# Repacking the late SBUF buffers: the FFN result aliased onto the scaling buffer, the residual slots laid out by halves, and residual prefetch moved half a step earlier

A Trainium2 kernel in raw Bass, reviewed for correctness before it was run.

## The reference

~~~python
import numpy as np
import jax
import jax.numpy as jnp
def _softmax(x, axis=-1):
    return jax.nn.softmax(x, axis=axis)
def _gelu(x):
    return jax.nn.gelu(x, approximate=True)
def _silu(x):
    return jax.nn.silu(x)
def _sigmoid(x):
    return jax.nn.sigmoid(x)
def _layernorm(x, axis=-1, eps=1e-05):
    m = jnp.mean(x, axis=axis, keepdims=True)
    v = jnp.var(x, axis=axis, keepdims=True)
    return (x - m) / jnp.sqrt(v + eps)
def _scatter_add(tgt, idx, src, axis=0):
    return tgt.at[idx].add(src)
def _segment_sum(src, seg, n):
    return jax.ops.segment_sum(src, seg, n)
kernel_name = 'mk_adaln_ffn_d1_seqx_r2_b68b1d'
def setup_inputs(seed: int=0):
    np.random.seed(seed)
    _w = jnp.asarray
    def _rec_inputs():
        import jax
        import jax.numpy as jnp
        _rk = jax.random.key(seed)
        x = -0.0002928 + 1 * jax.random.normal(jax.random.fold_in(_rk, 1), (8, 1024, 512), jnp.float32)
        _lenS = 1024 - jax.random.randint(jax.random.fold_in(_rk, 7), (8,), 0, max(1, 1024 // 4) + 1, jnp.int32)
        _lenS2 = 1024 - jax.random.randint(jax.random.fold_in(_rk, 8), (8,), 0, max(1, 1024 // 4) + 1, jnp.int32)
        cond_1024 = -0.00356592 + 0.997978 * jax.random.normal(jax.random.fold_in(_rk, 11), (8, 512), jnp.float32)
        return (x, cond_1024)
    x, cond_1024 = _rec_inputs()
    def _L0_cond_setup():
        import jax, jax.numpy as jnp
        import numpy as np
        B, T, D = (128, 32, 512)
        ADA, INTER, RANK = (512, 512, 8)
        LN_EPS = 1e-05
        def _layernorm(x, g, b):
            mu = jnp.mean(x, axis=-1, keepdims=True)
            var = jnp.var(x, axis=-1, keepdims=True)
            return (x - mu) * jax.lax.rsqrt(var + LN_EPS) * g + b
        key = jax.random.key(seed)
        ks = jax.random.split(key, 9)
        return {'x': jax.random.normal(ks[0], (B, T, D), dtype=jnp.float32), 'ada_emb': jax.random.normal(ks[1], (B, ADA), dtype=jnp.float32), 'base_layer': jax.random.normal(ks[2], (D, D), dtype=jnp.float32), 'w1': jax.random.normal(ks[3], (ADA, INTER), dtype=jnp.float32) * 0.02, 'b1': jnp.zeros((INTER,), dtype=jnp.float32), 'w2': jax.random.normal(ks[4], (INTER, 2 * D * RANK), dtype=jnp.float32) * 0.02, 'b2': jnp.zeros((2 * D * RANK,), dtype=jnp.float32), 'ln_g': jnp.ones((ADA,), dtype=jnp.float32), 'ln_b': jnp.zeros((ADA,), dtype=jnp.float32)}
    _L0_cond_all = _L0_cond_setup()
    _L0_cond_in = {k: v for k, v in _L0_cond_all.items() if k in ('base_layer', 'w1', 'b1', 'w2', 'b2', 'ln_g', 'ln_b')}
    del _L0_cond_all
    def _L0_ffn_setup():
        import jax, jax.numpy as jnp
        import numpy as np
        FP8_MAX = 448.0
        def quant_fp8(x):
            amax = jnp.max(jnp.abs(x)).astype(jnp.float32)
            scale = jnp.minimum(FP8_MAX / jnp.maximum(amax, 1e-12), FP8_MAX)
            x_fp8 = jnp.clip(x * scale, -FP8_MAX, FP8_MAX).astype(jnp.float8_e4m3fn)
            return (x_fp8, 1.0 / scale)
        key = jax.random.key(seed)
        k1, k2, k3 = jax.random.split(key, 3)
        B, S, IN, OUT = (4, 4096, 512, 512)
        input = jax.random.normal(k1, (B, S, IN), dtype=jnp.float32)
        bound = 1.0 / np.sqrt(IN)
        weight = jax.random.uniform(k2, (OUT, IN), dtype=jnp.float32, minval=-bound, maxval=bound)
        bias = jax.random.uniform(k3, (OUT,), dtype=jnp.float32, minval=-bound, maxval=bound)
        return {'input': input, 'weight': weight, 'bias': bias}
    _L0_ffn_all = _L0_ffn_setup()
    _L0_ffn_in = {k: v for k, v in _L0_ffn_all.items() if k in ('weight', 'bias')}
    del _L0_ffn_all
    return {'x': x, 'cond_1024': cond_1024, 'L0_cond_base_layer': _L0_cond_in['base_layer'], 'L0_cond_w1': _L0_cond_in['w1'], 'L0_cond_b1': _L0_cond_in['b1'], 'L0_cond_w2': _L0_cond_in['w2'], 'L0_cond_b2': _L0_cond_in['b2'], 'L0_cond_ln_g': _L0_cond_in['ln_g'], 'L0_cond_ln_b': _L0_cond_in['ln_b'], 'L0_ffn_weight': _L0_ffn_in['weight'], 'L0_ffn_bias': _L0_ffn_in['bias']}
def reference(x, cond_1024, L0_cond_base_layer, L0_cond_w1, L0_cond_b1, L0_cond_w2, L0_cond_b2, L0_cond_ln_g, L0_cond_ln_b, L0_ffn_weight, L0_ffn_bias):
    import jax
    import jax.numpy as jnp
    def _L0_cond_ref(x, ada_emb, base_layer, w1, b1, w2, b2, ln_g, ln_b):
        import jax, jax.numpy as jnp
        import numpy as np
        B, T, D = (128, 32, 512)
        ADA, INTER, RANK = (512, 512, 8)
        LN_EPS = 1e-05
        def _layernorm(x, g, b):
            mu = jnp.mean(x, axis=-1, keepdims=True)
            var = jnp.var(x, axis=-1, keepdims=True)
            return (x - mu) * jax.lax.rsqrt(var + LN_EPS) * g + b
        b, t, d = x.shape
        ae = _layernorm(ada_emb, ln_g, ln_b)
        h = jax.nn.gelu(ae @ w1 + b1, approximate=False)
        xw = h @ w2 + b2
        x_a, x_b = jnp.split(xw, 2, axis=-1)
        x_a = x_a.reshape(b, d, RANK)
        x_b = x_b.reshape(b, d, RANK)
        layer = base_layer[None, :, :] + jnp.einsum('bdr,bkr->bdk', x_a, x_b)
        out = jnp.einsum('btc,bco->bto', x, layer)
        return x + out
    def _L0_ffn_ref(input, weight, bias):
        import jax, jax.numpy as jnp
        import numpy as np
        FP8_MAX = 448.0
        def quant_fp8(x):
            amax = jnp.max(jnp.abs(x)).astype(jnp.float32)
            scale = jnp.minimum(FP8_MAX / jnp.maximum(amax, 1e-12), FP8_MAX)
            x_fp8 = jnp.clip(x * scale, -FP8_MAX, FP8_MAX).astype(jnp.float8_e4m3fn)
            return (x_fp8, 1.0 / scale)
        prev_shape = input.shape
        x2d = input.reshape(-1, weight.shape[1])
        w_fp8, w_scale = quant_fp8(weight)
        x_fp8, x_scale = quant_fp8(x2d)
        acc = jnp.matmul(x_fp8.astype(jnp.float32), w_fp8.astype(jnp.float32).T)
        out2d = (acc * (x_scale * w_scale) + bias).astype(jnp.bfloat16)
        out = out2d.reshape(*prev_shape[:-1], weight.shape[0]).astype(input.dtype)
        return out
    x = x + _L0_ffn_ref(_L0_cond_ref(x, cond_1024, L0_cond_base_layer, L0_cond_w1, L0_cond_b1, L0_cond_w2, L0_cond_b2, L0_cond_ln_g, L0_cond_ln_b), L0_ffn_weight, L0_ffn_bias)
    return x
_drawn_inputs = setup_inputs
def setup_inputs(seed=0):
    import zlib
    import numpy as np
    out = dict(_drawn_inputs(seed))
    spreads = {'L0_cond_b1': (0.0, 0.1),
     'L0_cond_b2': (0.0, 0.1),
     'L0_cond_ln_g': (1.0, 0.2),
     'L0_cond_ln_b': (0.0, 0.385)}
    factors = {'L0_ffn_bias': 29.165}
    for name, (base, spread) in spreads.items():
        noise = np.random.default_rng([zlib.crc32(name.encode()), seed]).standard_normal(out[name].shape)
        drawn = base * np.exp(spread * noise) if base else spread * noise
        out[name] = jnp.asarray(drawn.astype(out[name].dtype))
    for name, factor in factors.items():
        out[name] = (out[name] * factor).astype(out[name].dtype)
    return out
~~~

## The kernel before

This version passed the check below.

~~~python
import concourse.bass as bass
from concourse import mybir
from contextlib import ExitStack
B, T, D = 8, 1024, 512
RANK = 8
P = 128
KC = D // P
N = 512
HALVES = T // N
CHUNK = KC * N
SIDES = 2
SLICES = SIDES * RANK
BR = B * RANK
QUAD = 32
PER_STACK = QUAD // RANK
STACKS = B // PER_STACK
LN_EPS = 1e-5
FP8_MAX = 448.0
HALF_STEP = 8.0
KEEP_MASK = -16
TO_SMALLEST_STEP = 1.5 * 2.0 ** (23 - 9)
def adaln_ffn(nc, x, cond, base, w1, b1, w2, b2, ln_g, ln_b, w, bias, out):
    f32, f32r, bf16, i16 = mybir.dt.float32, mybir.dt.float32r, mybir.dt.bfloat16, mybir.dt.int16
    ALU, ACT, AX = mybir.AluOpType, mybir.ActivationFunctionType, mybir.AxisListType
    LAST = B - 1
    ctx = ExitStack()
    with ctx:
        def sb(name, shape, dt, scope=ctx):
            return scope.enter_context(nc.sbuf_tensor(name, shape, dt))
        def sem(name):
            return ctx.enter_context(nc.semaphore(name))
        y = sb("y", [P, B, KC, T], f32)
        w_q = sb("w_q", [P, KC, D], bf16)
        ident = sb("ident", [P, P], f32)
        ones_row = sb("ones_row", [1, P], f32)
        rank_mask = sb("rank_mask", [P, B], f32)
        b1_col = sb("b1_col", [P, KC], f32)
        g_col = sb("g_col", [P, KC], f32)
        lb_col = sb("lb_col", [P, KC], f32)
        bias_col = sb("bias_col", [P, KC], f32)
        tile_max = sb("tile_max", [P, 2 * B * HALVES], f32)
        part_max = sb("part_max", [P, 1], f32)
        w_part_max = sb("w_part_max", [P, 1], f32)
        w_max = sb("w_max", [P, 1], f32)
        all_max = sb("all_max", [1, 1], f32)
        sc = sb("sc", [P, 10], f32)
        w_scale, w_unscale, y_scale, unscale = (sc[:, n:n + 1] for n in (2, 3, 6, 8))
        w1_sb = y[:, LAST, 0:2, :].rearrange("p a (k n) -> p (a k) n", n=D)
        cond_sb = y[0:B, LAST, 2, 0:D]
        early = ExitStack()
        with early:
            h_spread = sb("h_spread", [P, KC, RANK, P], f32r, early)
            b2_sb = sb("b2_sb", [RANK, SIDES, D], f32, early)
            spread_b2 = sb("spread_b2", [RANK, P // RANK, RANK], f32, early)
            spread_rows = sb("spread_rows", [P, STACKS, P // QUAD, QUAD], f32, early)
            ae = sb("ae", [B, D], f32, early)
            bands = sb("bands", [P, P // QUAD, STACKS, PER_STACK], f32, early)
            ln_stats = sb("ln_stats", [B, nc.vector.BN_STATS_DIM], f32, early)
            ln_mv = sb("ln_mv", [B, nc.vector.BN_AGGR_DIM], f32, early)
            ln_s = sb("ln_s", [B, 3], f32, early)
            ae_t = sb("ae_t", [P, KC, B], f32, early)
            h_t = sb("h_t", [P, KC, B], f32, early)
            h_hi = sb("h_hi", [P, KC, B], f32r, early)
        mid = ExitStack()
        with mid:
            layer_hi = sb("layer_hi", [P, KC, D], f32r, mid)
            layer_lo = sb("layer_lo", [P, KC, D], f32r, mid)
            layer_sum = [sb(f"layer_sum{g}", [P, KC, D // 2], f32, mid) for g in range(2)]
            products = layer_sum[0][:, :, :].rearrange("p (s a) n -> p s (a n)", s=SIDES)
            base_sb = sb("base_sb", [P, KC, D], f32, mid)
            a_stack = sb("a_stack", [P, STACKS, D], f32r, mid)
            b_stack = sb("b_stack", [P, STACKS, D], f32r, mid)
            a_own = sb("a_own", [P, D], f32r, mid)
            part_hi = [sb(f"part_hi{n}", [P, KC, N], f32r, mid) for n in range(2)]
            part_lo = [sb(f"part_lo{n}", [P, KC, N], f32r, mid) for n in range(2)]
        late = ExitStack()
        with late:
            scaled = sb("scaled", [P, 2, T], f32, late)
            resid1b = sb("resid1b", [P, 2, T], f32, late)
            resid0 = sb("resid0", [P, KC, T], f32, late)
            resid1a = sb("resid1a", [P, 2, T], f32, late)
            head = sb("head", [P, N], f32, late)
            y_q = [sb(f"y_q{n}", [P, KC, T], bf16, late) for n in range(2)]
            pattern = sb("pattern", [P, 2, 2 * T], i16, late)
            ffn = [sb(f"ffn{j}", [P, T], bf16, late) for j in range(KC)]
        ps = ctx.enter_context(nc.psum_tensor("ps", [P, 8, N], f32))
        ps_t, ps_h = ps[:, 0, :], ps[:, 1, :]
        PRODUCT_BANK = 4
        FACTOR_BANK = (6, 2)
        ps_bcast, ps_row = ps[:, 4, 0:1], ps[0:1, 4, P:2 * P]
        small_in = sem("small_in")
        w1_in = sem("w1_in")
        b2_in = sem("b2_in")
        base_in = sem("base_in")
        w_in = sem("w_in")
        w2_in = [sem(f"w2_in{n}") for n in range(4)]
        x_in = [sem(f"x_in{n}") for n in range(2)]
        x0_in = sem("x0_in")
        resid_in = [sem(f"resid_in{n}") for n in range(2)]
        consts = sem("consts")
        spread_steps = sem("spread_steps")
        own = sem("own")
        ln_var = sem("ln_var")
        ln_std = sem("ln_std")
        ae_ready = sem("ae_ready")
        ae_moved = sem("ae_moved")
        ae_t_ready = sem("ae_t_ready")
        h_sum = sem("h_sum")
        h_ready = sem("h_ready")
        spread_ready = sem("spread_ready")
        w2_hi = sem("w2_hi")
        w2_lo = sem("w2_lo")
        w2_used = sem("w2_used")
        product_kept = sem("product_kept")
        factor_mm = sem("factor_mm")
        stack_hi = sem("stack_hi")
        stack_lo = sem("stack_lo")
        spread_zero = sem("spread_zero")
        head_kept = sem("head_kept")
        base_ready = sem("base_ready")
        own_ready = sem("own_ready")
        layer_mm = sem("layer_mm")
        layer_summed = sem("layer_summed")
        layer_hi_ready = sem("layer_hi_ready")
        layer_lo_ready = sem("layer_lo_ready")
        x_hi = sem("x_hi")
        x_lo = sem("x_lo")
        y_mm = sem("y_mm")
        y_kept = sem("y_kept")
        y_maxed = sem("y_maxed")
        wait_carrier = sem("wait_carrier")
        w_part_ready = sem("w_part_ready")
        w_max_ready = sem("w_max_ready")
        w_steps = sem("w_steps")
        w_q_ready = sem("w_q_ready")
        max_steps = sem("max_steps")
        part_max_ready = sem("part_max_ready")
        max_row = sem("max_row")
        all_max_ready = sem("all_max_ready")
        max_bcast = sem("max_bcast")
        scale_ready = sem("scale_ready")
        unscale_ready = sem("unscale_ready")
        y_scaled = sem("y_scaled")
        q_rounded = sem("q_rounded")
        q_cut = sem("q_cut")
        q_ready = sem("q_ready")
        ffn_mm = sem("ffn_mm")
        ffn_ready = sem("ffn_ready")
        added = sem("added")
        stored = sem("stored")
        def high_half(ap):
            return ap.bitcast(i16).rearrange("p k (n two) -> p k n two", two=2)[:, :, :, 1]
        def w2_slice(n):
            return y[:, n // 2, 2 * (n % 2):2 * (n % 2) + 2, :].rearrange("p a (k n) -> p (a k) n", n=N)
        def w2_half(i, n, j):
            return y[:, 2 * i + n // 2, 2 * (n % 2) + j, :].rearrange("p (k n) -> p k n", n=N) if isinstance(i, int) \
                else y[:, bass.ds(2 * i + n // 2, 1), 2 * (n % 2) + j, :].rearrange("p a (k n) -> p (a k) n", n=N)
        w_stage = y[:, LAST, 0:2, :]
        w_pattern = y[:, LAST, 2:3, :].rearrange("p a n -> p (a n)").bitcast(i16).rearrange("p (k n) -> p k n", k=2)
        def resid(t, h):
            if isinstance(t, int) and t < 3:
                return (y[:, LAST, 2 * h:2 * h + 2, :], resid0[:, 2 * h:2 * h + 2, :],
                        (resid1a, resid1b)[h][:, :, :])[t]
            return y[:, t - 3, 2 * h:2 * h + 2, :]
        block = ctx.enter_context(nc.Block())
        @block.sync
        def _(sp):
            for dst, src in ((cond_sb, cond), (g_col[:, :], ln_g), (lb_col[:, :], ln_b),
                             (b1_col[:, :], b1), (bias_col[:, :], bias)):
                sp.dma_start(dst, src).then_inc(small_in, 16)
            sp.dma_start(w1_sb, w1).then_inc(w1_in, 16)
            sp.dma_start(b2_sb[:, :, :], b2).then_inc(b2_in, 16)
            for n in range(4):
                sp.dma_start(w2_slice(n), w2[n]).then_inc(w2_in[n], 16)
            for n in range(4, SLICES):
                sp.wait_ge(w2_in[n % 4], 16 * (n // 4))
                if n == SLICES - 2:
                    sp.wait_ge(spread_ready, 1)
                sp.dma_start(w2_slice(n), w2[n]).then_inc(w2_in[n % 4], 16)
            sp.wait_ge(w2_lo, 4)
            sp.dma_start(y[:, 0, :, 0:N], x[0, :, :, 0:N]).then_inc(x_in[0], 16)
            sp.dma_start(base_sb[:, :, :], base).then_inc(base_in, 16)
            sp.dma_start(y[:, 0, :, N:T], x[0, :, :, N:T]).then_inc(x0_in, 16)
            def load_x(b, par, before):
                sp.wait_ge(w2_hi, 4 * b + 4)
                sp.wait_ge(w2_lo, 4 * b + 4)
                if before is not None:
                    sp.wait_ge(x_in[par], before)
                sp.dma_start(y[:, b, :, :], x[b]).then_inc(x_in[par], 16)
            load_x(1, 1, None)
            sp.wait_ge(w2_hi, 2 * SLICES)
            sp.wait_ge(w2_lo, 2 * SLICES)
            sp.dma_start(w_stage, w).then_inc(w_in, 16)
            for b in range(2, B):
                if b == LAST:
                    sp.wait_ge(w_q_ready, 1)
                load_x(b, b % 2, 16 * (b // 2))
            sp.wait_ge(layer_hi_ready, 2 * B)
            sp.wait_ge(layer_lo_ready, 2 * B)
            for h in range(2):
                sp.dma_start(resid(1, h), x[0, :, 2 * h:2 * h + 2, :]).then_inc(resid_in[1], 16)
            sp.dma_start(resid(2, 0), x[1, :, 0:2, :]).then_inc(resid_in[0], 16)
            sp.wait_ge(y_mm, 4 * B)
            sp.dma_start(resid(2, 1), x[1, :, 2:4, :]).then_inc(resid_in[0], 16)
            def load_resid(t):
                for h in range(2):
                    sp.wait_ge(q_rounded, KC * (t - 2) + 2 * h + 2)
                    if h == 0:
                        sp.wait_ge(resid_in[t % 2], 16 * (t - 2 + t % 2))
                    sp.dma_start(resid(t, h), x[t - 1, :, 2 * h:2 * h + 2, :]).then_inc(resid_in[t % 2], 16)
            for t in range(B):
                if 3 <= t + 3 < B:
                    load_resid(t + 3)
                for h in range(2):
                    if t < B - 1:
                        sp.wait_ge(added, 4 * t + 2 * h + 2)
                        sp.dma_start(out[t - 1 if t else LAST, :, 2 * h:2 * h + 2, :], resid(t, h)).then_inc(stored, 16)
            for j in range(KC):
                sp.wait_ge(added, 4 * LAST + j + 1)
                sp.dma_start(out[LAST - 1, :, j, :], resid(LAST, j // 2)[:, j % 2, :]).then_inc(stored, 16)
            sp.wait_ge(stored, 16 * (2 * (B - 1) + KC))
        @block.gpsimd
        def _(pool):
            pool.memset(ident[:, :], 0.0).then_inc(consts, 1)
            pool.memset(ones_row[:, :], 1.0).then_inc(consts, 1)
            pool.memset(bands[:, :, :, :], 1.0).then_inc(consts, 1)
            pool.memset(spread_b2[:, :, :], 0.0).then_inc(spread_steps, 1)
            pool.memset(spread_rows[:, :, :, :], 0.0).then_inc(spread_steps, 1)
            pool.wait_ge(consts, 3)
            pool.affine_select(out=ident[:, :], in_=ident[:, :], compare_op=ALU.not_equal, fill=1.0, base=0,
                               pattern=[[-1, P]], channel_multiplier=1).then_inc(consts, 1)
            pool.memset(h_spread[:, :, :, :].bitcast(f32), 0.0).then_inc(spread_zero, 1)
            pool.affine_select(out=bands[:, :, :, :], in_=bands[:, :, :, :], compare_op=ALU.is_ge, fill=0.0,
                               base=0, pattern=[[-QUAD, P // QUAD], [0, STACKS], [-RANK, PER_STACK]],
                               channel_multiplier=1).then_inc(consts, 1)
            pool.wait_ge(consts, 5)
            pool.affine_select(out=bands[:, :, :, :], in_=bands[:, :, :, :], compare_op=ALU.is_ge, fill=0.0,
                               base=RANK - 1, pattern=[[QUAD, P // QUAD], [0, STACKS], [RANK, PER_STACK]],
                               channel_multiplier=-1).then_inc(consts, 1)
            pool.wait_ge(spread_steps, 2)
            pool.affine_select(out=spread_b2[:, :, :], in_=spread_b2[:, :, :], compare_op=ALU.not_equal, fill=1.0,
                               base=0, pattern=[[0, P // RANK], [-1, RANK]], channel_multiplier=1)\
                .then_inc(spread_steps, 1)
            for part in range(2):
                pool.wait_ge(spread_steps, 3 + part)
                pool.affine_select(out=spread_rows[:, :, :, :], in_=spread_rows[:, :, :, :],
                                   compare_op=ALU.not_equal, fill=1.0, base=-BR * part,
                                   pattern=[[-QUAD, STACKS], [0, P // QUAD], [-1, QUAD]], channel_multiplier=1)\
                    .then_inc(spread_steps, 1)
            pool.wait_ge(w_part_ready, 1)
            pool.partition_all_reduce(w_max[:, :], w_part_max[:, :], P, bass.bass_isa.ReduceOp.max)\
                .then_inc(w_max_ready, 1)
        @block.scalar
        def _(act):
            act.wait_ge(ln_var, 1)
            act.activation(ln_s[:, 1:2], ln_s[:, 0:1], ACT.Sqrt).then_inc(ln_std, 1)
            def split_w2(i, n):
                act.wait_ge(w2_in[n], 16 * i + 16)
                for j in range(2):
                    if not (isinstance(i, int) and i == 0 and n < 2):
                        act.wait_ge(w2_used, 8 * i + 2 * n + j - 3)
                    act.activation(part_hi[n % 2][:, 2 * j:2 * j + 2, :], w2_half(i, n, j), ACT.Copy).then_inc(w2_hi, 1)
            for n in range(2):
                split_w2(0, n)
            for m in range(KC):
                act.wait_ge(h_sum, KC)
                act.activation(h_t[:, m, :], ps_h[:, B * m:B * (m + 1)], ACT.Gelu,
                               bias=b1_col[:, m:m + 1]).then_inc(h_ready, 1)
            def keep_product(s):
                act.wait_ge(w2_used, 2 * RANK * (s + 1))
                act.activation(products[:, s, :], ps[:, PRODUCT_BANK + s, :], ACT.Copy).then_inc(product_kept, 1)
            def split_x(b, h, par):
                if isinstance(b, int) and b == 0:
                    act.wait_ge(w2_used, 2 * (SLICES - 1 + h))
                else:
                    act.wait_ge(y_mm, 4 * b + 2 * h - 2)
                if isinstance(b, int) and b == 0 and h == 1:
                    act.wait_ge(x0_in, 16)
                else:
                    act.wait_ge(x_in[par], 16 * ((b + 2 - par) // 2) if isinstance(b, int) else 8 * (b - par) + 16)
                act.activation(part_hi[h][:, :, :], y[:, b, :, N * h:N * (h + 1)], ACT.Copy).then_inc(x_hi, 1)
            def keep_y(b, h, g, first_bank, waited=False):
                if not waited:
                    act.wait_ge(y_mm, 4 * b + 2 * h + g + 1)
                    if not isinstance(b, int):
                        act.sem_inc(wait_carrier, 1)
                bank = first_bank + 2 * g
                act.activation(y[:, b, 2 * g:2 * g + 2, N * h:N * (h + 1)], ps[:, bank:bank + 2, :],
                               ACT.Copy).then_inc(y_kept, 1)
            def split_layer(b, g):
                act.wait_ge(layer_summed, 2 * b + g + 1)
                if not (isinstance(b, int) and b == 0):
                    act.wait_ge(y_mm, 4 * b - 1 + g)
                act.activation(layer_hi[:, :, D // 2 * g:D // 2 * (g + 1)], layer_sum[g][:, :, :],
                               ACT.Copy).then_inc(layer_hi_ready, 1)
            def batch(b, par):
                split_x(b, 1, par)
                keep_y(b, 0, 0, 4 * par)
                split_x(b + 1, 0, 1 - par)
                keep_y(b, 0, 1, 4 * par, waited=True)
                for g in range(2):
                    split_layer(b + 1, g)
                    keep_y(b, 1, g, 4 * par, waited=True)
            for n in range(2, 4):
                split_w2(0, n)
            with act.Fori(1, 3) as i:
                for n in range(4):
                    split_w2(i, n)
            keep_product(0)
            split_w2(3, 0)
            act.wait_ge(factor_mm, STACKS)
            act.activation(a_stack[:, :, :], ps[:, FACTOR_BANK[0]:FACTOR_BANK[0] + STACKS, :], ACT.Copy)\
                .then_inc(stack_hi, 1)
            for n in range(1, 4):
                split_w2(3, n)
            split_x(0, 0, 0)
            keep_product(1)
            for s in range(STACKS):
                act.wait_ge(factor_mm, STACKS + s + 1)
                act.activation(b_stack[:, s, :], ps[:, FACTOR_BANK[1] + s, :], ACT.Copy).then_inc(stack_hi, 1)
            for g in range(2):
                split_layer(0, g)
            batch(0, 0)
            with act.Fori(0, (B - 2) // 2) as i:
                batch(2 * i + 1, 1)
                batch(2 * i + 2, 0)
            split_x(LAST, 1, 1)
            act.wait_ge(y_maxed, 4 * LAST + 1)
            act.activation(head[:, :], ps[:, 4, :], ACT.Copy).then_inc(head_kept, 1)
            def scale_y(t, h):
                act.activation(y[:, t - 1, 2 * h:2 * h + 2, :], y[:, t - 1, 2 * h:2 * h + 2, :], ACT.Copy,
                               scale=y_scale).then_inc(y_scaled, 1)
            def finish_ffn(t, j):
                act.wait_ge(ffn_mm, (1, 3, 3, 4)[j] if isinstance(t, int) and t == 0 else 4 * t + j + 1)
                if not (isinstance(t, int) and t == 0):
                    act.wait_ge(added, 4 * t + j - 3)
                act.activation(ffn[j][:, :], ps[:, 2 * j:2 * j + 2, :].rearrange("p a n -> p (a n)"), ACT.Identity,
                               bias=bias_col[:, j:j + 1], scale=unscale).then_inc(ffn_ready, 1)
            def second(t, last=False):
                for h in range(2):
                    finish_ffn(t, 2 * h)
                    finish_ffn(t, 2 * h + 1)
                    if not last:
                        scale_y(t + 2, h)
            act.wait_ge(scale_ready, 1)
            act.wait_ge(head_kept, 1)
            act.wait_ge(y_kept, 4 * LAST)
            for c in range(KC):
                if c >= 2:
                    act.wait_ge(q_rounded, c - 1)
                act.activation(scaled[:, c % 2, 0:N], head[:, :] if c == 0 else ps[:, 4 + c, :], ACT.Copy,
                               scale=y_scale).then_inc(y_scaled, 1)
                act.activation(scaled[:, c % 2, N:T], ps[:, c, :], ACT.Copy, scale=y_scale).then_inc(y_scaled, 1)
            for h in range(2):
                scale_y(1, h)
            act.wait_ge(unscale_ready, 1)
            second(0)
            with act.Fori(1, B - 2) as t:
                second(t)
            second(B - 2, last=True)
            second(LAST, last=True)
        @block.vector
        def _(dve):
            count = [0]
            def then(instruction):
                count[0] += 1
                instruction.then_inc(own, 1)
                dve.wait_ge(own, count[0])
            dve.wait_ge(small_in, 16 * 5)
            then(dve.bn_stats(out=ln_stats[:, :], in_=cond_sb))
            then(dve.bn_aggr(out=ln_mv[:, :], in_=ln_stats[:, :]))
            dve.tensor_scalar(ln_s[:, 0:1], ln_mv[:, 1:2], LN_EPS, None, ALU.add).then_inc(ln_var, 1)
            dve.wait_ge(ln_std, 1)
            then(dve.reciprocal(ln_s[:, 2:3], ln_s[:, 1:2]))
            dve.tensor_scalar(ae[:, :], cond_sb, ln_mv[:, 0:1], ln_s[:, 2:3], ALU.subtract, ALU.mult)\
                .then_inc(ae_ready, 1)
            for k in range(KC):
                dve.wait_ge(ae_moved, KC)
                dve.tensor_scalar(ae_t[:, k, :], ps_t[:, B * k:B * (k + 1)], g_col[:, k:k + 1], lb_col[:, k:k + 1],
                                  ALU.mult, ALU.add).then_inc(ae_t_ready, 1)
            def split_w2(i, n):
                for j in range(2):
                    dve.wait_ge(w2_hi, 8 * i + 2 * n + j + 1)
                    dve.tensor_tensor(part_lo[n % 2][:, 2 * j:2 * j + 2, :], w2_half(i, n, j),
                                      part_hi[n % 2][:, 2 * j:2 * j + 2, :].bitcast(f32), ALU.subtract)\
                        .then_inc(w2_lo, 1)
            split_w2(0, 0)
            dve.wait_ge(h_ready, KC)
            then(dve.tensor_copy(h_hi[:, :, :], h_t[:, :, :]))
            dve.wait_ge(spread_zero, 1)
            for r in range(RANK):
                dve.tensor_copy(h_spread[:, :, r, r:BR:RANK], h_hi[:, :, :].bitcast(f32))
                last = dve.tensor_tensor(h_spread[:, :, r, BR + r:P:RANK], h_t[:, :, :], h_hi[:, :, :].bitcast(f32),
                                         ALU.subtract)
            last.then_inc(spread_ready, 1)
            dve.wait_ge(consts, 6)
            dve.tensor_reduce(rank_mask[:, :], bands[:, :, :, :].rearrange("p q s n -> p (s n) q"), AX.X, ALU.add)\
                .then_inc(own, 1)
            count[0] += 1
            def stack_low(stack, s, bank, first, rows):
                at = stack[first:first + rows, s, :]
                return dve.tensor_tensor(at, ps[first:first + rows, bank, :], at.bitcast(f32), ALU.subtract)
            def own_rows(b):
                stack = a_stack[:, b // PER_STACK, :] if isinstance(b, int) else \
                    a_stack[:, bass.ds(b // PER_STACK, 1), :].rearrange("p a n -> p (a n)")
                dve.tensor_scalar(a_own[:, :], stack.bitcast(f32), rank_mask[:, b:b + 1] if isinstance(b, int)
                                  else rank_mask[:, bass.ds(b, 1)], None, ALU.mult).then_inc(own_ready, 1)
            def split_x(b, h):
                dve.wait_ge(x_hi, 2 * b + h + 1)
                dve.tensor_tensor(part_lo[h][:, :, :], y[:, b, :, N * h:N * (h + 1)],
                                  part_hi[h][:, :, :].bitcast(f32), ALU.subtract).then_inc(x_lo, 1)
            def sum_layer(b, first_bank):
                for g in range(2):
                    dve.wait_ge(layer_mm, 2 * b + g + 1)
                    if not (isinstance(b, int) and b == 0):
                        dve.wait_ge(layer_hi_ready, 2 * b + g - 1)
                    bank = first_bank + 2 * g
                    dve.tensor_tensor(layer_sum[g][:, :, :], ps[:, bank:bank + 2, :].rearrange("p a (c n) -> p (a c) n", c=2),
                                      base_sb[:, :, D // 2 * g:D // 2 * (g + 1)],
                                      ALU.add).then_inc(layer_summed, 1)
            def split_layer(b, g):
                dve.wait_ge(layer_hi_ready, 2 * b + g + 1)
                dve.tensor_tensor(layer_lo[:, :, D // 2 * g:D // 2 * (g + 1)], layer_sum[g][:, :, :],
                                  layer_hi[:, :, D // 2 * g:D // 2 * (g + 1)].bitcast(f32), ALU.subtract)\
                    .then_inc(layer_lo_ready, 1)
            def max_y(b, h, g):
                if isinstance(b, int) and b == LAST:
                    dve.wait_ge(y_mm, 4 * b + 2 * h + g + 1)
                    bank = 4 * (1 - h) + 2 * g
                    src = ps[:, bank:bank + 2, :]
                else:
                    dve.wait_ge(y_kept, 4 * b + 2 * h + g + 1)
                    src = y[:, b, 2 * g:2 * g + 2, N * h:N * (h + 1)]
                at = 4 * b + 2 * h + g
                dve.tensor_reduce(tile_max[:, at:at + 1] if isinstance(b, int) else tile_max[:, bass.ds(at, 1)],
                                  src, AX.XY, ALU.max,
                                  apply_absolute_value=True).then_inc(y_maxed, 1)
            def batch(b, par, last=False):
                if not last:
                    own_rows(b + 1)
                split_x(b, 1)
                for g in range(2):
                    max_y(b, 0, g)
                if not last:
                    sum_layer(b + 1, 4 * (1 - par))
                    split_x(b + 1, 0)
                for g in range(2):
                    if not last:
                        split_layer(b + 1, g)
                    max_y(b, 1, g)
            for n in range(1, 4):
                split_w2(0, n)
            with dve.Fori(1, 3) as i:
                for n in range(4):
                    split_w2(i, n)
            split_w2(3, 0)
            dve.wait_ge(stack_hi, 1)
            for q in (1, 3):
                last = stack_low(a_stack, slice(0, STACKS), slice(FACTOR_BANK[0], FACTOR_BANK[0] + STACKS), QUAD * q, QUAD)
            then(last)
            own_rows(0)
            for n in range(1, 4):
                split_w2(3, n)
            dve.wait_ge(base_in, 16)
            for k in range(KC):
                last = dve.tensor_tensor(base_sb[:, k, P * k:P * (k + 1)], base_sb[:, k, P * k:P * (k + 1)],
                                         ident[:, :], ALU.add)
            last.then_inc(base_ready, 1)
            split_x(0, 0)
            for s in range(STACKS):
                dve.wait_ge(stack_hi, 1 + s + 1)
                stack_low(b_stack, s, FACTOR_BANK[1] + s, 2 * QUAD, 2 * QUAD).then_inc(stack_lo, 1)
            dve.wait_ge(base_ready, 1)
            sum_layer(0, 4)
            for g in range(2):
                split_layer(0, g)
            batch(0, 0)
            step = [0]
            def w_then(instruction):
                step[0] += 1
                instruction.then_inc(w_steps, 1)
                dve.wait_ge(w_steps, step[0])
            dve.wait_ge(w_in, 16)
            dve.tensor_reduce(w_part_max[:, :], w_stage, AX.XY, ALU.max, apply_absolute_value=True)\
                .then_inc(w_part_ready, 1)
            dve.wait_ge(w_max_ready, 1)
            w_then(dve.tensor_scalar(sc[:, 0:1], w_max[:, :], 1e-12, None, ALU.max))
            w_then(dve.reciprocal(sc[:, 1:2], sc[:, 0:1]))
            w_then(dve.tensor_scalar(w_scale, sc[:, 1:2], FP8_MAX, FP8_MAX, ALU.mult, ALU.min))
            w_then(dve.reciprocal(w_unscale, w_scale))
            w_then(dve.tensor_scalar(w_stage, w_stage, w_scale, None, ALU.mult))
            w_then(dve.tensor_scalar(w_pattern, high_half(w_stage), HALF_STEP, None, ALU.add))
            w_then(dve.tensor_scalar(w_pattern, w_pattern, KEEP_MASK, None, ALU.bitwise_and))
            dve.tensor_scalar(w_q[:, :, :].rearrange("p (a k) n -> p a (k n)", a=2), w_pattern.bitcast(bf16),
                              TO_SMALLEST_STEP, TO_SMALLEST_STEP, ALU.add, ALU.subtract).then_inc(w_q_ready, 1)
            with dve.Fori(0, (B - 2) // 2) as i:
                batch(2 * i + 1, 1)
                batch(2 * i + 2, 0)
            batch(LAST, LAST % 2, last=True)
            dve.wait_ge(y_maxed, 4 * B)
            dve.tensor_reduce(part_max[:, :], tile_max[:, :], AX.X, ALU.max).then_inc(part_max_ready, 1)
            dve.wait_ge(max_row, 1)
            dve.tensor_reduce(all_max[:, :], ps_row, AX.X, ALU.max).then_inc(all_max_ready, 1)
            dve.wait_ge(max_bcast, 1)
            dve.tensor_scalar(sc[:, 4:5], ps_bcast, 1e-12, None, ALU.max).then_inc(max_steps, 1)
            dve.wait_ge(max_steps, 1)
            dve.reciprocal(sc[:, 5:6], sc[:, 4:5]).then_inc(max_steps, 1)
            dve.wait_ge(max_steps, 2)
            dve.tensor_scalar(y_scale, sc[:, 5:6], FP8_MAX, FP8_MAX, ALU.mult, ALU.min).then_inc(scale_ready, 1)
            dve.wait_ge(scale_ready, 1)
            dve.reciprocal(sc[:, 7:8], y_scale).then_inc(max_steps, 1)
            dve.wait_ge(max_steps, 3)
            dve.tensor_scalar(unscale, sc[:, 7:8], w_unscale, None, ALU.mult).then_inc(unscale_ready, 1)
            def round_up(t, h):
                dve.wait_ge(q_ready, KC * t - KC + 2 * h + 2)
                dve.wait_ge(y_scaled, 2 * KC + 2 * (t - 1) + h + 1)
                dve.tensor_scalar(pattern[:, h, :].rearrange("p (k n) -> p k n", k=2),
                                  high_half(y[:, t - 1, 2 * h:2 * h + 2, :]), HALF_STEP, None,
                                  ALU.add).then_inc(q_rounded, 2)
            def cut(t, h):
                dve.wait_ge(q_rounded, KC * t + 2 * h + 2)
                dve.tensor_scalar(pattern[:, h, :], pattern[:, h, :], KEEP_MASK, None, ALU.bitwise_and)\
                    .then_inc(q_cut, 2)
            def small_steps(t, h, par):
                dve.wait_ge(q_cut, KC * t + 2 * h + 2)
                if h == 0 and not (isinstance(t, int) and t < 2):
                    dve.wait_ge(ffn_mm, 4 * t - 4)
                dve.tensor_scalar(y_q[par][:, 2 * h:2 * h + 2, :].rearrange("p k n -> p (k n)"),
                                  pattern[:, h, :].bitcast(bf16), TO_SMALLEST_STEP, TO_SMALLEST_STEP,
                                  ALU.add, ALU.subtract).then_inc(q_ready, 2)
            def add_x(t, j, par):
                if j == 0 and not (isinstance(t, int) and t == 0):
                    dve.wait_ge(resid_in[par], 16 * (t + par))
                dve.wait_ge(ffn_ready, 4 * t + j + 1)
                at = resid(t, j // 2)[:, j % 2, :]
                dve.tensor_tensor(at, at, ffn[j][:, :], ALU.add).then_inc(added, 1)
            def second(t, par, last=False):
                if not last:
                    for step_of in (round_up, cut):
                        for h in range(2):
                            step_of(t + 1, h)
                    for h in range(2):
                        small_steps(t + 1, h, 1 - par)
                for j in range(KC):
                    add_x(t, j, par)
            def piece(c):
                return pattern[:, c // 2, T * (c % 2):T * (c % 2 + 1)]
            def round_up_chunk(c):
                dve.wait_ge(y_scaled, 2 * c + 2)
                dve.tensor_scalar(piece(c).rearrange("p (a n) -> p a n", a=1),
                                  high_half(scaled[:, c % 2:c % 2 + 1, :]), HALF_STEP, None, ALU.add)\
                    .then_inc(q_rounded, 1)
            def cut_chunk(c):
                dve.wait_ge(q_rounded, c + 1)
                dve.tensor_scalar(piece(c), piece(c), KEEP_MASK, None, ALU.bitwise_and).then_inc(q_cut, 1)
            def small_steps_chunk(c):
                dve.wait_ge(q_cut, c + 1)
                dve.tensor_scalar(y_q[0][:, c, :], piece(c).bitcast(bf16), TO_SMALLEST_STEP, TO_SMALLEST_STEP,
                                  ALU.add, ALU.subtract).then_inc(q_ready, 1)
            round_up_chunk(0)
            cut_chunk(0)
            for c in range(1, KC):
                round_up_chunk(c)
                small_steps_chunk(c - 1)
                cut_chunk(c)
            small_steps_chunk(KC - 1)
            second(0, 0)
            second(1, 1)
            second(2, 0)
            with dve.Fori(0, (B - 4) // 2) as i:
                second(2 * i + 3, 1)
                second(2 * i + 4, 0)
            second(LAST, LAST % 2, last=True)
        @block.tensor
        def _(pe):
            pe.wait_ge(consts, 6)
            pe.wait_ge(ae_ready, 1)
            for k in range(KC):
                pe.matmul(ps_t[:, B * k:B * (k + 1)], ae[:, P * k:P * (k + 1)], ident[0:B, 0:B],
                          start=True, stop=True).then_inc(ae_moved, 1)
            pe.wait_ge(w1_in, 16)
            pe.wait_ge(ae_t_ready, KC)
            for m in range(KC):
                for k in range(KC):
                    last = pe.matmul(ps_h[:, B * m:B * (m + 1)], y[:, LAST, k // 2, D * (k % 2) + P * m:D * (k % 2) + P * (m + 1)], ae_t[:, k, :],
                                     start=(k == 0), stop=(k == KC - 1))
                last.then_inc(h_sum, 1)
            pe.wait_ge(b2_in, 16)
            pe.wait_ge(spread_steps, 5)
            def start_factors(side):
                for s in range(STACKS):
                    pe.matmul(ps[:, FACTOR_BANK[side] + s, :], spread_b2[:, :, :].rearrange("p a n -> p (a n)"),
                              b2_sb[:, side, :], start=True, stop=False)
            def finish_factors(side):
                pe.wait_ge(product_kept, side + 1)
                for s in range(STACKS):
                    pe.matmul(ps[:, FACTOR_BANK[side] + s, :], spread_rows[:, s, :, :].rearrange("p a n -> p (a n)"),
                              products[:, side, :], start=False, stop=True).then_inc(factor_mm, 1)
            for side in range(SIDES):
                start_factors(side)
            pe.wait_ge(spread_ready, 1)
            for n in range(SLICES):
                side, r = n // RANK, n % RANK
                for j in range(2):
                    pe.wait_ge(w2_lo, 2 * n + j + 1)
                    for k in range(2 * j, 2 * j + 2):
                        for part in (part_hi, part_lo):
                            last = pe.matmul(ps[:, PRODUCT_BANK + side, :], h_spread[:, k, r, :], part[n % 2][:, k, :],
                                             start=(r == 0 and k == 0 and part is part_hi),
                                             stop=(r == RANK - 1 and k == KC - 1 and part is part_lo))
                    last.then_inc(w2_used, 1)
                if n == RANK + 2:
                    finish_factors(0)
            finish_factors(1)
            def layer(b, first_bank):
                stack = b_stack[:, b // PER_STACK, :] if isinstance(b, int) else \
                    b_stack[:, bass.ds(b // PER_STACK, 1), :].rearrange("p a n -> p (a n)")
                pe.wait_ge(own_ready, b + 1)
                for g in range(2):
                    if not (isinstance(b, int) and b < 2):
                        pe.wait_ge(y_kept, 4 * b - 5 + g)
                    cols = slice(D // 2 * g, D // 2 * (g + 1))
                    for c in range(KC):
                        at = ps[:, first_bank + 2 * g + c // 2, D // 2 * (c % 2):D // 2 * (c % 2 + 1)]
                        last = pe.matmul(at, a_own[:, P * c:P * (c + 1)], stack[:, cols], start=True, stop=True)
                    last.then_inc(layer_mm, 1)
            def x_layer(b, h, first_bank, last_tile=False):
                pe.wait_ge(x_lo, 2 * b + h + 1)
                for g in range(2):
                    if h == 0:
                        pe.wait_ge(layer_lo_ready, 2 * b + g + 1)
                    else:
                        pe.wait_ge(y_kept, 4 * b - 2 + g + 1 if last_tile else 4 * b + g + 1)
                    for m in range(2):
                        c = 2 * g + m
                        for k in range(KC):
                            w_hi = layer_hi[:, k, P * c:P * (c + 1)]
                            w_lo = layer_lo[:, k, P * c:P * (c + 1)]
                            for w_part, x_part in ((w_hi, part_hi), (w_hi, part_lo), (w_lo, part_hi)):
                                last = pe.matmul(ps[:, first_bank + c, :], w_part, x_part[h][:, k, :],
                                                 start=(k == 0 and w_part is w_hi and x_part is part_hi),
                                                 stop=(k == KC - 1 and w_part is w_lo))
                    last.then_inc(y_mm, 1)
            def batch(b, par, last=False):
                x_layer(b, 0, 4 * par)
                if not last:
                    layer(b + 1, 4 * (1 - par))
                x_layer(b, 1, 4 * (1 - par if last else par), last_tile=last)
            pe.wait_ge(stack_lo, 1)
            layer(0, 4)
            pe.wait_ge(stack_lo, STACKS)
            batch(0, 0)
            with pe.Fori(0, (B - 2) // 2) as i:
                batch(2 * i + 1, 1)
                batch(2 * i + 2, 0)
            batch(LAST, LAST % 2, last=True)
            pe.wait_ge(part_max_ready, 1)
            pe.wait_ge(head_kept, 1)
            pe.matmul(ps_row, part_max[:, :], ident[:, :], start=True, stop=True).then_inc(max_row, 1)
            pe.wait_ge(all_max_ready, 1)
            pe.matmul(ps_bcast, ones_row[:, :], all_max[:, :], start=True, stop=True).then_inc(max_bcast, 1)
            def add_chunk(par, j, k):
                for h in range(HALVES):
                    last = pe.matmul(ps[:, 2 * j + h, :], w_q[:, k, P * j:P * (j + 1)],
                                     y_q[par][:, k, N * h:N * (h + 1)], start=(k == 0), stop=(k == KC - 1))
                if k == KC - 1:
                    last.then_inc(ffn_mm, 1)
            def second(t, par):
                pe.wait_ge(q_ready, KC * t + KC)
                for j in range(KC):
                    pe.wait_ge(ffn_ready, 4 * t + j - 3)
                    for k in range(KC):
                        add_chunk(par, j, k)
            pe.wait_ge(w_q_ready, 1)
            pe.wait_ge(y_scaled, 4)
            for k in range(KC):
                pe.wait_ge(q_ready, k + 1)
                for j in (0, 2):
                    add_chunk(0, j, k)
            pe.wait_ge(y_scaled, 2 * KC)
            for j in (1, 3):
                for k in range(KC):
                    add_chunk(0, j, k)
            with pe.Fori(0, (B - 2) // 2) as i:
                second(2 * i + 1, 1)
                second(2 * i + 2, 0)
            second(LAST, LAST % 2)
def kernel(x, cond_1024, L0_cond_base_layer, L0_cond_w1, L0_cond_b1, L0_cond_w2, L0_cond_b2, L0_cond_ln_g,
           L0_cond_ln_b, L0_ffn_weight, L0_ffn_bias):
    import numpy as np
    import concourse.bacc as bacc
    from concourse.bass_utils import run_bass_kernel_spmd
    def rows(a):
        a = np.asarray(a)
        return a.reshape(KC, P, -1).transpose(1, 0, 2)
    def column(a):
        return np.asarray(a).reshape(KC, P).T
    w2 = np.asarray(L0_cond_w2)
    b2 = np.asarray(L0_cond_b2)
    arrays = {
        "x": np.asarray(x).reshape(B, T, KC, P).transpose(0, 3, 2, 1),
        "cond": np.asarray(cond_1024),
        "base": rows(L0_cond_base_layer),
        "w1": rows(L0_cond_w1),
        "b1": column(L0_cond_b1),
        "w2": w2.reshape(KC, P, SIDES, D, RANK).transpose(2, 4, 1, 0, 3).reshape(SLICES, P, KC, D),
        "b2": b2.reshape(SIDES, D, RANK).transpose(2, 0, 1),
        "ln_g": column(L0_cond_ln_g),
        "ln_b": column(L0_cond_ln_b),
        "w": rows(np.asarray(L0_ffn_weight).T),
        "bias": column(L0_ffn_bias),
    }
    arrays = {f"in_{k}": np.ascontiguousarray(v) for k, v in arrays.items()}
    nc = bacc.Bacc("TRN2", target_bir_lowering=False, num_devices=1)
    args = [nc.dram_tensor(k, v.shape, mybir.dt.from_np(v.dtype), kind="ExternalInput").ap()
            for k, v in arrays.items()]
    out = nc.dram_tensor("out", (B, P, KC, T), mybir.dt.float32, kind="ExternalOutput").ap()
    adaln_ffn(nc, *args, out)
    got = run_bass_kernel_spmd(nc, [arrays], core_ids=[0]).results[0]["out"]
    return np.ascontiguousarray(got.transpose(0, 3, 2, 1).reshape(B, T, D))
~~~

## The change

The change frees 8 KiB per partition in the last phase by letting the four bf16 `ffn` rows live in `scaled`, which is only needed for the first tile. The freed space becomes another half-tile residual slot, so the dedicated residual storage grows from four halves to five (`resid_a`, `resid_b`) and the first half of tile 3 can be loaded before any part of `y` is free. `part_hi` and `part_lo` are interleaved so that the two buffers of half 0 lie next to each other and can be refilled once the last half-0 matmuls finish. From there each residual half is loaded as soon as the matching half of a `y` tile has been rounded.

~~~diff
--- before.py
+++ after.py
@@ -70,20 +70,19 @@
             base_sb = sb("base_sb", [P, KC, D], f32, mid)
             a_stack = sb("a_stack", [P, STACKS, D], f32r, mid)
             b_stack = sb("b_stack", [P, STACKS, D], f32r, mid)
             a_own = sb("a_own", [P, D], f32r, mid)
-            part_hi = [sb(f"part_hi{n}", [P, KC, N], f32r, mid) for n in range(2)]
-            part_lo = [sb(f"part_lo{n}", [P, KC, N], f32r, mid) for n in range(2)]
+            part_hi, part_lo = zip(*[[sb(f"part_{which}{n}", [P, KC, N], f32r, mid) for which in ("hi", "lo")]
+                                     for n in range(2)])
         late = ExitStack()
         with late:
             scaled = sb("scaled", [P, 2, T], f32, late)
-            resid1b = sb("resid1b", [P, 2, T], f32, late)
-            resid0 = sb("resid0", [P, KC, T], f32, late)
-            resid1a = sb("resid1a", [P, 2, T], f32, late)
+            ffn = [scaled[:, j // 2, T // 2 * (j % 2):T // 2 * (j % 2 + 1)].bitcast(bf16) for j in range(KC)]
+            pattern = sb("pattern", [P, 2, 2 * T], i16, late)
+            resid_a = sb("resid_a", [P, 3, 2, T], f32, late)
             head = sb("head", [P, N], f32, late)
+            resid_b = sb("resid_b", [P, 2, 2, T], f32, late)
             y_q = [sb(f"y_q{n}", [P, KC, T], bf16, late) for n in range(2)]
-            pattern = sb("pattern", [P, 2, 2 * T], i16, late)
-            ffn = [sb(f"ffn{j}", [P, T], bf16, late) for j in range(KC)]
         ps = ctx.enter_context(nc.psum_tensor("ps", [P, 8, N], f32))
         ps_t, ps_h = ps[:, 0, :], ps[:, 1, :]
         PRODUCT_BANK = 4
         FACTOR_BANK = (6, 2)
@@ -157,12 +156,14 @@
                 else y[:, bass.ds(2 * i + n // 2, 1), 2 * (n % 2) + j, :].rearrange("p a (k n) -> p (a k) n", n=N)
         w_stage = y[:, LAST, 0:2, :]
         w_pattern = y[:, LAST, 2:3, :].rearrange("p a n -> p (a n)").bitcast(i16).rearrange("p (k n) -> p k n", k=2)
         def resid(t, h):
-            if isinstance(t, int) and t < 3:
-                return (y[:, LAST, 2 * h:2 * h + 2, :], resid0[:, 2 * h:2 * h + 2, :],
-                        (resid1a, resid1b)[h][:, :, :])[t]
-            return y[:, t - 3, 2 * h:2 * h + 2, :]
+            if isinstance(t, int) and t == 0:
+                return y[:, LAST, 2 * h:2 * h + 2, :]
+            if isinstance(t, int) and 2 * t + h < 7:
+                half = 2 * t + h - 2
+                return resid_a[:, half, :, :] if half < 3 else resid_b[:, half - 3, :, :]
+            return y[:, t - 3, 0:2, :] if h else y[:, t - 4, 2:4, :]
         block = ctx.enter_context(nc.Block())
         @block.sync
         def _(sp):
             for dst, src in ((cond_sb, cond), (g_col[:, :], ln_g), (lb_col[:, :], ln_b),
@@ -196,22 +197,25 @@
                     sp.wait_ge(w_q_ready, 1)
                 load_x(b, b % 2, 16 * (b // 2))
             sp.wait_ge(layer_hi_ready, 2 * B)
             sp.wait_ge(layer_lo_ready, 2 * B)
-            for h in range(2):
-                sp.dma_start(resid(1, h), x[0, :, 2 * h:2 * h + 2, :]).then_inc(resid_in[1], 16)
-            sp.dma_start(resid(2, 0), x[1, :, 0:2, :]).then_inc(resid_in[0], 16)
-            sp.wait_ge(y_mm, 4 * B)
-            sp.dma_start(resid(2, 1), x[1, :, 2:4, :]).then_inc(resid_in[0], 16)
-            def load_resid(t):
-                for h in range(2):
-                    sp.wait_ge(q_rounded, KC * (t - 2) + 2 * h + 2)
-                    if h == 0:
-                        sp.wait_ge(resid_in[t % 2], 16 * (t - 2 + t % 2))
-                    sp.dma_start(resid(t, h), x[t - 1, :, 2 * h:2 * h + 2, :]).then_inc(resid_in[t % 2], 16)
+            def load_resid(t, h):
+                sp.dma_start(resid(t, h), x[t - 1, :, 2 * h:2 * h + 2, :]).then_inc(resid_in[t % 2], 16)
+            load_resid(1, 0)
+            load_resid(1, 1)
+            load_resid(2, 0)
+            sp.wait_ge(y_mm, 4 * LAST + 2)
+            load_resid(2, 1)
+            sp.wait_ge(resid_in[1], 32)
+            load_resid(3, 0)
             for t in range(B):
-                if 3 <= t + 3 < B:
-                    load_resid(t + 3)
+                if t + 3 < B:
+                    sp.wait_ge(q_rounded, KC * (t + 1) + 2)
+                    load_resid(t + 3, 1)
+                if t + 4 < B:
+                    sp.wait_ge(q_rounded, KC * (t + 1) + 4)
+                    sp.wait_ge(resid_in[t % 2], 16 * (t + 2 + t % 2))
+                    load_resid(t + 4, 0)
                 for h in range(2):
                     if t < B - 1:
                         sp.wait_ge(added, 4 * t + 2 * h + 2)
                         sp.dma_start(out[t - 1 if t else LAST, :, 2 * h:2 * h + 2, :], resid(t, h)).then_inc(stored, 16)
@@ -333,11 +337,17 @@
             def finish_ffn(t, j):
                 act.wait_ge(ffn_mm, (1, 3, 3, 4)[j] if isinstance(t, int) and t == 0 else 4 * t + j + 1)
                 if not (isinstance(t, int) and t == 0):
                     act.wait_ge(added, 4 * t + j - 3)
-                act.activation(ffn[j][:, :], ps[:, 2 * j:2 * j + 2, :].rearrange("p a n -> p (a n)"), ACT.Identity,
+                act.activation(ffn[j], ps[:, 2 * j:2 * j + 2, :].rearrange("p a n -> p (a n)"), ACT.Identity,
                                bias=bias_col[:, j:j + 1], scale=unscale).then_inc(ffn_ready, 1)
             def second(t, last=False):
+                if isinstance(t, int) and t == 0:
+                    for j in range(KC):
+                        finish_ffn(t, j)
+                    for h in range(2):
+                        scale_y(t + 2, h)
+                    return
                 for h in range(2):
                     finish_ffn(t, 2 * h)
                     finish_ffn(t, 2 * h + 1)
                     if not last:
@@ -532,9 +542,9 @@
                 if j == 0 and not (isinstance(t, int) and t == 0):
                     dve.wait_ge(resid_in[par], 16 * (t + par))
                 dve.wait_ge(ffn_ready, 4 * t + j + 1)
                 at = resid(t, j // 2)[:, j % 2, :]
-                dve.tensor_tensor(at, at, ffn[j][:, :], ALU.add).then_inc(added, 1)
+                dve.tensor_tensor(at, at, ffn[j], ALU.add).then_inc(added, 1)
             def second(t, par, last=False):
                 if not last:
                     for step_of in (round_up, cut):
                         for h in range(2):
@@ -566,11 +576,13 @@
             small_steps_chunk(KC - 1)
             second(0, 0)
             second(1, 1)
             second(2, 0)
-            with dve.Fori(0, (B - 4) // 2) as i:
-                second(2 * i + 3, 1)
+            second(3, 1)
+            with dve.Fori(0, (B - 6) // 2) as i:
                 second(2 * i + 4, 0)
+                second(2 * i + 5, 1)
+            second(6, 0)
             second(LAST, LAST % 2, last=True)
         @block.tensor
         def _(pe):
             pe.wait_ge(consts, 6)
~~~

## The check

The check is the build for the chip, then a run in the instruction-level simulator with its race detector on. The run must end, and the outputs must be finite and agree with the reference within bounds. The ways it can end:

A. it passes
B. a data race: two accesses to the same memory (SBUF, PSUM or DRAM) that nothing orders, a PSUM bank conflict among them
C. a semaphore race: a wait that different increments can meet, or an increment or clear that is not ordered with a wait and can change what the wait sees
D. deadlock or hang: instructions wait on each other for ever, whether the build finds the cycle, the simulator stops, or the run times out
E. NaN or inf turns up in an output or on the way
F. wrong values: finite, but they differ from the reference by more than the check allows
G. a read of memory that was never written or still holds another tile's data, or an access out of bounds
H. the build refuses the kernel: no space, an operand or instruction that the hardware rules do not allow, or a check of the builder such as low-precision accumulation
I. the chip stops the program with an error

## The review, before the run

**Address overlap of `mid` and `late`.** Offsets are bytes per partition from the scope base, and both scopes come to 75776.
- `mid`: layer_hi 0, layer_lo 8192, layer_sum 16384, base_sb 24576, a_stack 32768, b_stack 36864, a_own 40960, part_hi0 43008, part_lo0 51200, part_hi1 59392, part_lo1 67584.
- `late`: scaled 0, pattern 8192, resid_a 16384–40960, head 40960, resid_b 43008–59392, y_q0 59392, y_q1 67584.

**`resid_b` over part_hi0 and part_lo0.** This place deserves the least trust, because its DMA starts while PE still runs the last tile.
- `sp.wait_ge(y_mm, 4 * LAST + 2)` waits for 30, which is reached at the end of `x_layer(LAST, 0)`, the last reader of `part_*[0]`.
- The remaining half reads only `part_*[1]`, layer_hi and layer_lo.
- The earlier writes by ScalarE and VectorE are ordered through `x_hi`, `x_lo` and `y_mm`. Safe.

**`resid_a`.** Its three halves cover layer_sum, base_sb and a_stack/b_stack. They are loaded after `layer_hi_ready` and `layer_lo_ready` reach 16, which follows the last `layer_mm` and every read of those buffers. Safe.

**`pattern`, `y_q0`, `y_q1`.** They replace layer_lo, part_hi1 and part_lo1. VectorE itself waits for `y_mm` 32 in `max_y(LAST, 1, 1)` before writing any of them. Safe.

**`ffn` over `scaled`.**
- The last reads of `scaled` are `round_up_chunk(2)` and `round_up_chunk(3)`.
- The first `ffn` write waits for `ffn_mm` ≥ 1, and PE gives that only after `q_ready` ≥ 4. That follows `q_cut` 4 and `q_rounded` 4, so both halves are dead.
- For t ≥ 1, `act.wait_ge(added, 4 * t + j - 3)` still protects each row.
- 512 fp32 bitcast to bf16 gives the [P, 1024] that the activation and the add need.

**`resid(t, h)` mapping.**
- t=1 uses resid_a 0 and 1. t=2 uses resid_a 2 and resid_b 0. t=3 uses resid_b 1 and `y[:,0,0:2]`.
- t=4..7 use `y[:,t-4,2:4]` for h=0 and `y[:,t-3,0:2]` for h=1. No slot is used twice.
- VectorE peels t=3 and t=6. Its loop makes one trip for t=4 and 5, where the dynamic branch gives the same slots. `par` equals t % 2 everywhere.

**Reuse of `y` by loads.** `q_rounded` reaches 4t+6 after `round_up(t+1, 0)` has read `y[:,t,0:2]`, and 4t+8 after the other half. These are the values SP waits for before loading (t+3, 1) and (t+4, 0). The in-place `scale_y` precedes both through `y_scaled`.

**`resid_in` counts.**
- Even tiles reach 32, 64, 96; odd tiles reach 32, 64, 96, 128. These match `16 * (t + par)`.
- Load (3,0) waits for `resid_in[1]` 32. Load (t+4, 0) waits for `16 * (t + 2 + t % 2)`: 32, 64, 64, 96.
- Each is the full total of earlier loads of that parity, including (t+2, 1) issued one trip earlier. A later tile's increments cannot satisfy an earlier tile's wait. The two halves of one tile share a wait for their sum.

**Deadlock.** SP trip t needs `round_up(t+1, ·)`, which VectorE issues at the start of `second(t)`, before any add there. `add_x(t)` needs loads issued no later than SP trip t-3. Finishing all four rows before `scale_y(2, ·)` delays only `second(1)`, and nothing in tile 0 needs it. No cycle.

**Other checks.**
- `part_hi` and `part_lo` are now tuples. Indexing works and `part is part_hi` still compares the same objects.
- PSUM use is unchanged: banks 0, 1, 4, 5 are free at `y_scaled` 4, the rest at 8.
- All fourteen residual halves are loaded and the final `stored` total is unchanged.
- The arithmetic is unchanged, so the numerics are too.

Remaining doubt lies in the one-trip loop and in reliance on exact allocator packing, on which the earlier version also relied.

A 91%, B 4%, C 1%, D 1%, E 0.5%, F 1%, G 0.5%, H 1%, I 0%

Forecast: A.

## The result

The version passed the check.

## Which parts matter

Each of these was run through the same check:

- the change without its part at lines 74 to 75 (from `part_hi = [sb(f"part_hi{n}", [P, KC, N], f32r, mid) for n in range(2)]`) of the kernel before: failed with a data race ("RaceCondition: Single-core race (core 0) / WRITE(resid_b) without proper synchronization with prior op READ(part_hi1) which is PE instruction #955, but this WRITE is only synchronized with PE instructions through #940. The current op is SDMA packets on HWDGE queue of SP (qSPDynamicHW) engines 0,1,2,3,4,5,6,7,8,9,10,11,12,13,14,15 (#38 on engine 0). / Prior Instruction I-2015 :  PE Matmult out=[dt.float32@ps_set+512:[[4096, 128], [1, 512]]] in=[dt.float32r@part_hi1_set:[[2048, 128], [1, 512]], dt.float32r@layer_lo_set+128:[[2048, 128], [1, 128]]] start_te")
- the change without its part at lines 200 to 213 (from `for h in range(2):`) of the kernel before: passed the check
- the change without its part at lines 536 to 573 (from `dve.tensor_tensor(at, at, ffn[j][:, :], ALU.add).then_inc(added, 1)`) of the kernel before: was refused by the build ("IndexError: For AP AP { tensor: Py(0x7f994dcbd940), offset: Int(0), ap: BoxedI64Pairs([[32768, 128], [4096, 8], [1024, 4], [1, 1024]]), const_val: None, runtime_checks: RuntimeChecks(None), dep_tracking_offset: None }, index RuntimeValue(val=BinaryOp(left=RuntimeValue(val=BinaryOp(left=RuntimeValue(val=RegisterHandles(handles=(RegisterHandle(name="DVE_DVE___fori_1210_i_snap_1213", engine=DVE),)), min_val=0, max_val=1, guaranteed_mod_val=0, out_of_modulus=1), right=RuntimeValue(val=2, min_val=2, max_val=2, guaranteed_mod_val=0, out_of_modulus=2), op=mult)")

## Why

The riskiest place is `resid_b`, because it is filled while PE still works on the last tile. Counted from the scope base in bytes per partition, `mid` and `late` are both 75776 long, and `resid_b` covers 43008 to 59392. With the new declaration order those bytes are `part_hi0` and `part_lo0`.

`sp.wait_ge(y_mm, 4 * LAST + 2)` waits for 30, the count at the end of `x_layer(LAST, 0)`. The remaining half reads `part_hi[1]`, `part_lo[1]` and the two layer buffers, so the two loads that follow do not touch anything still in use.

The run without the reordering settles this. With the old order the two halves of `resid_b` fall on `part_hi0` and `part_hi1`. The half for `load_resid(3, 0)` then lies on `part_hi1`. The tool reported that "WRITE(resid_b)" was not ordered after "READ(part_hi1)" by PE. The reported matmul writes `ps` at element 512, which is bank 1, and reads `layer_lo` from column 128. That is `c = 1` of a half 1, and only the last tile's half 1 comes after the awaited count. So a line that looks like a tidier list is what makes the early wait valid.

**`resid_a`.** Its bytes are 16384 to 40960: `layer_sum`, `base_sb`, `a_stack` and `b_stack`. Both waits for `2 * B` on `layer_hi_ready` and `layer_lo_ready` come first, and those counts follow the last `layer_mm`.

**`ffn` over `scaled`.** The first `finish_ffn` waits for `ffn_mm` 1. PE gives that after `pe.wait_ge(q_ready, k + 1)` with k = 3, and VectorE has by then read both halves of `scaled`. From tile 1 on, `act.wait_ge(added, 4 * t + j - 3)` guards each row. Giving `ffn` its own 8192 bytes again beside five residual halves would make `late` longer than `mid` and leave the total above the usable 208 KiB by this count (not run).

**Index range on VectorE.** For t ≥ 4 and h = 0, `resid` returns `y[:, t - 4, 2:4, :]`. If t = 3 stays in the loop, the dynamic index starts at -1. The run with the old loop was refused with an IndexError on an AP of `y`'s shape, with an index built from `i * 2`. The text is cut off before the reason, so the value -1 is counted from the code. Peeling `second(3, 1)` sends t = 3 through the static branch.

**Reloading `y`.** `round_up(t + 1, 0)` brings `q_rounded` to 4t + 6 and the other half to 4t + 8. SP waits for these values before loading (t + 3, 1) and (t + 4, 0). One step less would let a load overwrite a half not yet rounded (not run).

**`resid_in`.** From tile 3 on, the load of a tile's first half waits for the whole total of the earlier tiles of its parity: 32 before (3, 0), then 32, 64, 64, 96 in the loop. The load of the second half has no such wait of its own, but SP issues it after the first. VectorE's `16 * (t + par)` therefore cannot be met by a later tile's increments.

The run with the old SP code passed. It fits the new slots because it asks for more: `4 * B` before (2, 1), and 4(t-2) + 2 and 4(t-2) + 4 before the two halves of tile t. The first needs only 4(t-2) when t ≥ 4, the second only 4(t-2) + 2. The earlier prefetch is therefore a matter of when, not of correctness.

The evidence does not settle whether any time is saved, nor whether ScalarE's new order in tile 0 is needed. Neither was run on its own.

## On a chip

The skill's DMA page says that only the full 16 per DMA shows that its data has landed and that increments of DMAs sharing a semaphore can mix; by the code, every `resid_in` wait asks for the whole total through some tile, and no load of the next tile of that parity is issued before that total is reached, so this hazard seems closed on a chip as well. No run on a chip and no timing is shown, so the gain from the earlier loads is open.

## The review in hindsight

The forecast was right. The deciding step was the byte map of both scopes, followed by "which is reached at the end of `x_layer(LAST, 0)`, the last reader of `part_*[0]`". It named `resid_b` over the two half-0 buffers as the place to trust least, and the run with the old declaration order raced there.

It read the tuples only as a question of indexing and identity and did not say that their order is the condition for the early wait. The map it had drawn shows it: with the old order the second half of `resid_b` falls on `part_hi1`. In the same way it noted that VectorE peels t = 3 without saying that `t - 4` would otherwise start at -1, which by the code is the likely reason why the build refused the kernel when the loop was put back.

One detail is loose. The load (2, 1), which the first loop wait on `resid_in` counts, is issued before the loop and not "one trip earlier". The totals are right all the same.

## What to carry to other kernels

When one scope of buffers lies over another, work out the byte offsets on both sides and check each early wait against the buffers that really share those bytes. The order of declarations is then part of the synchronisation, and here undoing a reordering alone caused a race. When an index formula gains a smaller offset, recompute its minimum over every dynamic loop that uses it, because the build bounds the index over the loop's whole range.
